# A change to a kernel

A Trainium2 kernel in Tile for eight cores. Each change is traced through the code before it is run; then its result is given, and at the end why.

## The inputs

From the reference program:

~~~python
kernel_name = 'mk_pixart_seq_d2_seqx_r4_7b0447'
~~~

The reference program's inputs, by name, type and shape, before any split over the cores:

~~~text
x: bfloat16 [8, 112, 256]
ctx_1024: bfloat16 [8, 375, 256]
cond_1024: bfloat16 [8, 256]
L0_xcond_Wq: bfloat16 [256, 256]
L0_xcond_bq: bfloat16 [256]
L0_xcond_Wkv: bfloat16 [256, 512]
L0_xcond_bkv: bfloat16 [512]
L0_xcond_Wp: bfloat16 [256, 256]
L0_xcond_bp: bfloat16 [256]
L0_xcond_Wss_q: bfloat16 [256, 512]
L0_xcond_bss_q: bfloat16 [512]
L0_xcond_Wss_kv: bfloat16 [256, 512]
L0_xcond_bss_kv: bfloat16 [512]
L1_xcond_ada_w: bfloat16 [256, 1536]
L1_xcond_ada_b: bfloat16 [1536]
L1_xcond_qkv_w: bfloat16 [256, 768]
L1_xcond_qkv_b: bfloat16 [768]
L1_xcond_self_o_w: bfloat16 [256, 256]
L1_xcond_self_o_b: bfloat16 [256]
L1_xcond_norm2_g: bfloat16 [256]
L1_xcond_norm2_b: bfloat16 [256]
L1_xcond_q_w: bfloat16 [256, 256]
L1_xcond_q_b: bfloat16 [256]
L1_xcond_kv_w: bfloat16 [256, 512]
L1_xcond_kv_b: bfloat16 [512]
L1_xcond_cross_o_w: bfloat16 [256, 256]
L1_xcond_cross_o_b: bfloat16 [256]
L1_xcond_mlp_w1: bfloat16 [256, 1024]
L1_xcond_mlp_b1: bfloat16 [1024]
L1_xcond_mlp_w2: bfloat16 [1024, 256]
L1_xcond_mlp_b2: bfloat16 [256]
~~~

## The kernel

This version passes the check below.

~~~python
from concourse import mybir, bass
ACT = mybir.ActivationFunctionType
ALU = mybir.AluOpType
ET = mybir.EngineType
F32 = mybir.dt.float32
F32R = mybir.dt.float32r
BF = mybir.dt.bfloat16
I32 = mybir.dt.int32
T = 112
C = 256
KP = [128, 128, 119]
NH = 16
L_MIN = 1e-30
L_MAX = 1e35
FILL = {0: 4400, 16: 224, 18: 48, 28: 992}
D = 16
def input_shard_spec():
    b = ("core_a", "core_b", "hbm")
    return {"x": (b, None, None), "ctx_1024": (b, None, None), "cond_1024": (b, None)}
def kernel(tc, ins, outs):
    nc = tc.nc
    out = outs[0]
    V, A, G, PE, SP = nc.vector, nc.scalar, nc.gpsimd, nc.tensor, nc.sync
    engines = {ET.PE, ET.Activation, ET.DVE, ET.Pool, ET.SP}
    with tc.sbuf_pool(name="c", bufs=1) as c, tc.psum_pool(name="ps", bufs=1) as pp:
        res = c.tile([128, C], BF, name="res")
        with tc.manual_schedule(engines=engines):
            flag, exact = body(tc, ins, c, pp, res)
            bad = nc.values_load(flag[0:1, 0:1], min_val=0, max_val=1)
            with tc.If(bad > 0, preferred_fallthrough_block=False):
                exact()
        every = c.tile([128, 8, C], BF, name="every")
        H = C // 2
        with tc.collective(replica_groups=[list(range(8))], shared_outs=[every[:]], sems=2) as cc:
            n = [cc.remote_dma_broadcast_einops(every[0:T, :, h * H:(h + 1) * H], res[0:T, h * H:(h + 1) * H],
                                                remote_sem=cc.sems[h], repeat="R p f -> S p R f") for h in range(2)]
            for h in range(2):
                cc.wait_inc(cc.sems[h], n[h], acquire=[every[:]])
        nc.sync.dma_start(out=out[:, :, :].rearrange("b t c -> t b c"), in_=every[0:T])
def body(tc, ins, c, pp, res):
    nc = tc.nc
    V, A, G, SP = nc.vector, nc.scalar, nc.gpsimd, nc.sync
    def sb(name, shape, dt=BF):
        return c.tile(shape, dt, name=name)
    def sc(dt=F32):
        return pp.tile([128, 2, 512] if dt == F32 else [128, 2, 1024], dt, name="sc", tag="sc", bufs=2)
    def bank(tag, dt=F32):
        return pp.tile([128, 512] if dt == F32 else [128, 1024], dt, name=tag, tag=tag)
    def misc(dt=F32):
        return bank("misc", dt)
    def wt(key, name, lo=0, hi=None, kt=2):
        n = (hi or ins[key].shape[1]) - lo
        t = sb(name, [128, kt, n])
        return t, ins[key][:, lo:lo + n].rearrange("(k p) n -> p k n", p=128)
    def wload(eng, *a, **kw):
        t, src = wt(*a, **kw)
        eng.dma_start(out=t[:], in_=src)
        return t
    def wload_perm(eng, key, name):
        t = sb(name, [128, 2, C])
        w = ins[key][:, :].rearrange("(hf g r) n -> hf r g n", hf=2, g=2)
        for hf in range(2):
            eng.dma_start(out=t[hf * 64:(hf + 1) * 64, :, :], in_=w[hf])
        return t
    wz = sb("wz", [128, 256])
    V.memset(wz[:].bitcast(F32), 0.0)
    spare = [None, False]
    seq = [0]
    def use_spare(bank_, fresh=0):
        spare[0], spare[1] = bank_, fresh
    def keep_clock():
        n = FILL.get(seq[0], 0)
        seq[0] += 1
        while n > 0 and spare[0] is not None:
            k = min(n, 256)
            nc.tensor.matmul(spare[0][:, 256:256 + k], lhsT=wz[:, 0:128], rhs=wz[:, 0:k], start=spare[1] > 0, stop=True, skip_group_check=True)
            spare[1] = 0
            n -= k
        if spare[1] == 1:
            spare[1] = 0
    class Filled:
        def matmul(self, *a, **kw):
            keep_clock()
            return nc.tensor.matmul(*a, **kw)
        def transpose(self, *a, **kw):
            keep_clock()
            return nc.tensor.transpose(*a, **kw)
    PE = Filled()
    ctx = sb("ctx", [128, 3, C])
    x = sb("x", [128, C])
    condc = sb("condc", [128, 2])
    Bc0 = sb("Bc0", [128, 128])
    Bc1 = sb("Bc1", [128, 128])
    B0 = sb("B0", [128, 2 * C])
    B = sb("B", [128, 4096])
    V.memset(ctx[96:128, 2, :], 0.0)
    V.memset(Bc0[:], 0.0)
    V.memset(B0[:].bitcast(F32), 0.0)
    V.memset(Bc1[:], 0.0)
    Bc2 = sb("Bc2", [128, 128])
    V.memset(Bc2[:], 0.0)
    SP.dma_start(out=ctx[:, 0:2, :], in_=ins["ctx_1024"][0, 0:256, :].rearrange("(t p) c -> p t c", p=128))
    with nc.allow_non_contiguous_dma(reason="column load of cond"):
        A.dma_start(out=condc[:], in_=ins["cond_1024"][0, :].rearrange("(n p) -> p n", p=128))
    A.preload_act_table_set("natural_log_exp_and_others")
    A.dma_start(out=x[0:T, :], in_=ins["x"][0, :, :])
    A.dma_start(out=ctx[0:119, 2, :], in_=ins["ctx_1024"][0, 256:375, :])
    wss_kvs = wload(SP, "L0_xcond_Wss_kv", "wss_kvs", 0, 256)
    wss_q = wload(SP, "L0_xcond_Wss_q", "wss_q")
    wk0 = wload(SP, "L0_xcond_Wkv", "wk0", 0, 256)
    wq0 = wload(SP, "L0_xcond_Wq", "wq0")
    wss_kvb = wload(SP, "L0_xcond_Wss_kv", "wss_kvb", 256, 512)
    wv0 = wload(SP, "L0_xcond_Wkv", "wv0", 256, 512)
    for r, key, lo, hi in ((0, "L1_xcond_ada_b", 0, 1536), (12, "L0_xcond_bkv", 256, 512), (14, "L1_xcond_qkv_b", 512, 768),
                           (16, "L1_xcond_kv_b", 256, 512)):
        SP.dma_start(out=Bc2[r:r + (hi - lo) // 128, :], in_=ins[key][lo:hi].rearrange("(n p) -> n p", p=128))
    ada = wload(SP, "L1_xcond_ada_w", "ada")
    wp0 = wload_perm(SP, "L0_xcond_Wp", "wp0")
    qkv1 = wload(SP, "L1_xcond_qkv_w", "qkv1")
    so1 = wload_perm(SP, "L1_xcond_self_o_w", "so1")
    kv2 = wload(SP, "L1_xcond_kv_w", "kv2")
    q2 = wload(SP, "L1_xcond_q_w", "q2")
    co2 = wload_perm(SP, "L1_xcond_cross_o_w", "co2")
    w1 = wload(SP, "L1_xcond_mlp_w1", "w1")
    w2 = wload(SP, "L1_xcond_mlp_w2", "w2", kt=8)
    def chunks(dst, r, key, lo, hi):
        n = (hi - lo) // 128
        G.dma_start(out=dst[r:r + n, :], in_=ins[key][lo:hi].rearrange("(n p) -> n p", p=128))
    def row(dst, o, key, lo, hi):
        G.dma_start(out=dst[0:1, o:o + hi - lo], in_=ins[key][lo:hi].rearrange("(o n) -> o n", o=1))
    chunks(Bc0, 4, "L0_xcond_bss_kv", 0, 512)
    chunks(Bc0, 0, "L0_xcond_bss_q", 0, 512)
    ident = sb("ident", [128, 128])
    G.memset(ident[:], 0.0)
    G.affine_select(out=ident[:], in_=ident[:], compare_op=ALU.not_equal, fill=1.0, base=0,
                    pattern=[[-1, 128]], channel_multiplier=1)
    pi = sb("pi", [128, 1], I32)
    G.iota(pi[:], pattern=[[0, 1]], base=0, channel_multiplier=1)
    row(B0, 0, "L0_xcond_bq", 0, 256)
    mask = sb("mask", [128, 2], F32)
    mask2 = sb("mask2", [128, 2, T], F32)
    odd = sb("odd", [128, 1], I32)
    oddf = sb("oddf", [128, 1], F32)
    row(B0, 256, "L0_xcond_bp", 0, 256)
    r_qkv1, r_ada, r_o1, r_q2, r_v2, r_o2, r_m2, r_b1 = 0, 768, 1792, 2048, 2304, 2560, 2816, 3072
    r_g1, r_g2 = r_ada, r_ada + 768
    e0 = sb("e0", [128, 128])
    V.memset(e0[:], 0.0)
    V.memset(e0[0:1, :], 1.0)
    eps5 = sb("eps5", [128, 1], F32)
    eps6 = sb("eps6", [128, 1], F32)
    V.memset(eps5[:], 1e-5)
    V.memset(eps6[:], 1e-6)
    one0 = sb("one0", [128, 4], F32)
    V.memset(one0[:, 0:2], 1.0)
    V.memset(one0[:, 2:4], 0.0)
    hT = sb("hT", [128, 2, 128])
    OT = sb("OT", [128, 2, 128])
    h1 = sb("h1", [128, 8, 128])
    ones = sb("ones", [128, 1])
    V.memset(ones[:], 1.0)
    V.memset(hT[:, :, T:128], 0.0)
    V.memset(OT[:, :, T:128], 0.0)
    V.memset(h1[:, :, T:128], 0.0)
    Pt = [sb(f"P{i}", [128, 912]) for i in range(6)]
    for p in Pt:
        V.memset(p[:, 896:912], 0.0)
    KT0 = sb("KT0", [128, 2, 384])
    KT1 = sb("KT1", [128, 2, 128])
    KT2 = sb("KT2", [128, 2, 384])
    V.memset(KT1[:, :, T:128], 0.0)
    sel = sb("sel", [128, 2, 192])
    V.memset(sel[:], 0.0)
    Vt = [sb("V0", [128, 3, NH, 17]), sb("V1", [128, 1, NH, 17]), sb("V2", [128, 3, NH, 17])]
    for v in Vt:
        V.memset(v[:, :, :, 16:17], 1.0)
    def hd(a):
        return a.rearrange("p (h d) -> p h d", d=D)
    def ln_small(mvt, eps, n, name):
        lv = sb(name + "l", [128, 1], F32)
        r = sb(name + "r", [128, 1], F32)
        A.activation(lv[0:n, :], mvt, ACT.Ln, bias=eps[0:n, :])
        A.activation(r[0:n, :], lv[0:n, :], ACT.Exp, scale=-0.5)
        return r
    st = sb("st", [128, 4, 6], F32)
    mv = sb("mv", [128, 4, 2], F32)
    cn = sb("cn", [128, 3, C])
    ec = sb("ec", [128, 2], F32)
    silu = sb("silu", [128, 2])
    xn = sb("xn", [128, C])
    m_kv = sb("m_kv", [128, 4], F32)
    m_q = sb("m_q", [128, 4], F32)
    wk0s = sb("wk0s", [128, 2, C])
    wv0s = sb("wv0s", [128, 2, C])
    cnT = sb("cnT", [128, 2, 3, 128])
    ctT = sb("ctT", [128, 2, 3, 128])
    def ctx_tr(ps, src, t):
        for k in range(2):
            PE.transpose(ps[:, k * 128:(k + 1) * 128], src[:, t, k * 128:(k + 1) * 128], ident[:])
    def v2(ps):
        return ps[:, 0:256].rearrange("p (k n) -> p k n", k=2)
    def modcols(o, w, cols, Bc, r0, ncol):
        for j in range(ncol):
            for k in range(2):
                PE.matmul(o[:, j:j + 1], lhsT=w[:, k, cols + j * 128:cols + (j + 1) * 128], rhs=silu[:, k:k + 1],
                          start=(j == 0 and k == 0), stop=False, skip_group_check=True)
        PE.matmul(o, lhsT=Bc[:], rhs=ident[:, r0:r0 + ncol], start=False, stop=True, skip_group_check=True)
    def cnorm(t):
        V.tensor_scalar(cn[:, t, :], ctx[:, t, :], mv[:, t, 0:1], rs[t][:], op0=ALU.subtract, op1=ALU.mult)
    rs = [None] * 3
    A.activation(ec[:], condc[:], ACT.Exp, scale=-1.0)
    V.bn_stats(st[:, 0, :], ctx[:, 0, :])
    V.tensor_scalar(ec[:], ec[:], 1.0, None, op0=ALU.add)
    V.bn_stats(st[0:T, 3, :], x[0:T, :])
    V.bn_aggr(mv[:, 0, :], st[:, 0, :])
    V.tensor_scalar(odd[:], pi[:], 4, 1, op0=ALU.logical_shift_right, op1=ALU.bitwise_and)
    G.tensor_copy(oddf[:], odd[:])
    G.tensor_scalar(mask[:, 0:1], oddf[:], -0.25, 0.25, op0=ALU.mult, op1=ALU.add)
    G.tensor_scalar(mask[:, 1:2], oddf[:], 0.25, None, op0=ALU.mult)
    for e in range(2):
        G.tensor_copy(mask2[:, e, :], mask[:, e:e + 1].to_broadcast([128, T]))
    for gp in range(2):
        G.tensor_copy(sel[:, gp, 64:128], ident[:, gp * 64:(gp + 1) * 64])
    G.memset(B[:].bitcast(F32), 0.0)
    row(B, r_qkv1, "L1_xcond_qkv_b", 0, 768)
    row(B, r_ada, "L1_xcond_ada_b", 512, 1536)
    row(B, r_o1, "L1_xcond_self_o_b", 0, 256)
    chunks(Bc1, 12, "L1_xcond_norm2_g", 0, 256)
    chunks(Bc1, 14, "L1_xcond_norm2_b", 0, 256)
    row(B, r_q2, "L1_xcond_q_b", 0, 256)
    row(B, r_o2, "L1_xcond_cross_o_b", 0, 256)
    row(B, r_m2, "L1_xcond_mlp_b2", 0, 256)
    row(B, r_b1, "L1_xcond_mlp_b1", 0, 1024)
    V.reciprocal(ec[:], ec[:])
    V.bn_aggr(mv[0:T, 3, :], st[0:T, 3, :])
    V.tensor_tensor(silu[:], ec[:], condc[:], op=ALU.mult)
    rs[0] = ln_small(mv[:, 0, 1:2], eps5, 128, "c0")
    rx = ln_small(mv[0:T, 3, 1:2], eps5, T, "cx")
    mods = misc()
    use_spare(mods, 1)
    mods2 = bank("X")
    modcols(mods[:, 0:2], wss_kvs, 0, Bc0, 4, 2)
    modcols(mods2[:, 0:4], wss_q, 0, Bc0, 0, 4)
    V.bn_stats(st[:, 1, :], ctx[:, 1, :])
    cnorm(0)
    V.tensor_scalar(m_kv[:, 0:2], mods[:, 0:2], 1.0, None, op0=ALU.add)
    V.tensor_scalar(wk0s[:, 0, :], wk0[:, 0, :], m_kv[:, 0:1], None, op0=ALU.mult)
    A.activation(wk0s[:, 1, :], wk0[:, 1, :], ACT.Copy, scale=m_kv[:, 1:2])
    V.tensor_scalar(xn[0:T, :], x[0:T, :], mv[0:T, 3, 0:1], rx[0:T, :], op0=ALU.subtract, op1=ALU.mult)
    use_spare(bank("av1"), 2)
    tr0 = bank("av0", BF)
    ctx_tr(tr0, cn, 0)
    V.tensor_tensor(m_q[:], mods2[:, 0:4], one0[:], op=ALU.add)
    V.bn_aggr(mv[:, 1, :], st[:, 1, :])
    px = [bank("av1", BF), sc(BF)]
    spare[0] = None
    for k in range(2):
        PE.transpose(px[k][:, 0:T] if k == 0 else px[k][:, 0, 0:T], xn[0:T, k * 128:(k + 1) * 128], ident[0:T, 0:T])
    A.activation(cnT[:, :, 0, :], v2(tr0), ACT.Copy)
    V.tensor_scalar(hT[:, 0, 0:T], px[0][:, 0:T], m_q[:, 0:1], m_q[:, 2:3], op0=ALU.mult, op1=ALU.add)
    A.activation(hT[:, 1, 0:T], px[1][:, 0, 0:T], ACT.Identity, scale=m_q[:, 1:2], bias=m_q[:, 3:4])
    rs[1] = ln_small(mv[:, 1, 1:2], eps5, 128, "c1")
    def kmm(ps, w, c0, src, t):
        for hf in range(2):
            for k in range(2):
                PE.matmul(ps[:, hf * 128:(hf + 1) * 128], lhsT=w[:, k, c0 + hf * 128:c0 + (hf + 1) * 128], rhs=src[:, k, t, :],
                          start=(k == 0), stop=(k == 1))
    qbds = [sb(f"qbd{i}", [128, 2, 2, T]) for i in range(3)]
    qbd = qbds[0]
    def q_pre(q, brow, o, w=None, sh=None):
        for hf in range(2):
            PE.matmul(q[hf], lhsT=brow[:, o + hf * 128:o + (hf + 1) * 128], rhs=e0[:, 0:T], start=True, stop=False,
                      skip_group_check=True)
            if w is not None:
                for k in range(2):
                    PE.matmul(q[hf], lhsT=w[:, k, hf * 128:(hf + 1) * 128], rhs=sh[:, k, 0:T],
                              start=False, stop=False, skip_group_check=True)
    def q_main(q, w):
        for hf in range(2):
            for k in range(2):
                PE.matmul(q[hf], lhsT=w[:, k, hf * 128:(hf + 1) * 128], rhs=hT[:, k, 0:T],
                          start=False, stop=(k == 1), skip_group_check=True)
    def q_evac0(q):
        V.tensor_tensor(qbd[:, 0, :, :], q[0].unsqueeze(1).to_broadcast([128, 2, T]), mask2[:], op=ALU.mult)
    def q_evac1(q, eng=None):
        if eng is None:
            for e in range(2):
                A.activation(qbd[:, 1, e, :], q[1], ACT.Copy, scale=mask[:, e:e + 1])
        else:
            V.tensor_tensor(qbd[:, 1, :, :], q[1].unsqueeze(1).to_broadcast([128, 2, T]), mask2[:], op=ALU.mult)
    qfull = [None]
    def qtiles():
        qfull[0] = misc()
        return [qfull[0][:, 0:T], sc()[:, 0, 0:T]]
    kps = bank("av0")
    kmm(kps, wk0s, 0, cnT, 0)
    V.tensor_copy(KT0[:, :, 0:128], v2(kps))
    q = qtiles()
    q_pre(q, B0, 0)
    use_spare(bank("X"), 2)
    q_main(q, wq0)
    tr2 = bank("av1", BF)
    q_evac0(q)
    q_evac1(q)
    cnorm(1)
    V.bn_stats(st[:, 2, :], ctx[:, 2, :])
    V.bn_aggr(mv[:, 2, :], st[:, 2, :])
    rs[2] = ln_small(mv[:, 2, 1:2], eps5, 128, "c2")
    X = None
    xstate = [True]
    def xadd(pairs):
        for l, r in pairs:
            PE.matmul(X[:, 0:C], lhsT=l, rhs=r, start=xstate[0], stop=True, skip_group_check=True)
            xstate[0] = False
    def bcast(src, name):
        t = sb(name, [128, 2, 128])
        V.tensor_copy(t[:], src.unsqueeze(2).to_broadcast([128, 2, 128]))
        return t
    O = sb("O", [128, C])
    recs = sb("recs", [128, 3, 2, 8], F32)
    lim = sb("lim", [128, 2, 48])
    flag = sb("flag", [128, 1], I32)
    cm = sb("cm", [128, 2])
    kneg = sb("kneg", [128, 2], F32)
    inv_n = sb("inv_n", [128, 1])
    V.memset(inv_n[:], 1.0 / sum(KP))
    def scores(s, KTt, kt, gp):
        for hf in range(2):
            for gi in range(2):
                g = gp * 2 + gi
                PE.matmul(s[:, gi, hf * 224:(hf + 1) * 224], lhsT=KTt[32 * g:32 * g + 32, hf, kt * 128:(kt + 1) * 128],
                          rhs=qbd[32 * g:32 * g + 32, hf, :, :].rearrange("p e t -> p (e t)"),
                          start=True, stop=True, tile_position=(32 * g, 0))
    def finish_attention(a, avs, wo, bcol, fill):
        rec = recs[:, a]
        def norm(gp):
            a3 = avs[gp][0:T, 0:136].rearrange("p (h d) -> p h d", d=17)
            V.reciprocal(rec[0:T, gp, :], a3[:, :, 16])
            V.tensor_tensor(hd(O[0:T, gp * 128:(gp + 1) * 128]), a3[:, :, 0:D],
                            rec[0:T, gp, :].unsqueeze(2).to_broadcast([T, 8, D]), op=ALU.mult)
        def tro(gp, tag):
            ps = bank(tag, BF)
            PE.transpose(ps[:, 0:T], O[0:T, gp * 128:(gp + 1) * 128], ident[0:T, 0:T])
            return ps
        norm(0)
        t0 = tro(0, "misc")
        A.activation(OT[:, 0, 0:T], t0[:, 0:T], ACT.Identity, bias=bcol[:, 0:1])
        norm(1)
        fill("t0")
        t1 = tro(1, "av0")
        V.tensor_scalar(OT[:, 1, 0:T], t1[:, 0:T], bcol[:, 1:2], None, op0=ALU.add)
        xadd([(OT[:, 0, :], wo[:, 0, :])])
        fill("t1")
        xadd([(OT[:, 1, :], wo[:, 1, :])])
        fill("end")
    def attention(a, KTt, Vtile, kps, wo, bcol, fills, lag=0):
        steps = [(kt, gp) for kt in range(len(kps)) for gp in range(2)]
        n = len(steps)
        s = {}
        avs = [None, None]
        nxt = [0]
        def sco(i):
            s[i] = sc()
            scores(s[i], KTt, *steps[i])
        def avm(i):
            kt, gp = steps[i]
            kp = kps[kt]
            if avs[gp] is None:
                avs[gp] = bank(f"av{gp}")
                if a == 0:
                    use_spare(avs[gp], 1)
            for j in range(8):
                gi, hf, e = j // 4, (j // 2) % 2, j % 2
                h = hf * 8 + (gp * 2 + gi) * 2 + e
                m = hf * 4 + gi * 2 + e
                PE.matmul(avs[gp][:, m * 17:(m + 1) * 17], lhsT=Pt[i][0:kp, j * T:j * T + 128], rhs=Vtile[0:kp, kt, h, :],
                          start=(kt == 0 and j == 0), stop=(kt == len(kps) - 1), skip_group_check=True)
        def fill(k):
            for f in fills.get(k, ()):
                f()
        sco(0)
        fill("s0")
        sco(1)
        fill("s1")
        for i, (kt, gp) in enumerate(steps):
            kp = kps[kt]
            A.activation(Pt[i][0:kp, 0:896].rearrange("p (g n) -> p g n", g=2), s[i][0:kp, :, 0:448], ACT.Exp)
            if i + 2 < n:
                sco(i + 2)
            fill(i)
            top = i if i == n - 1 or not lag else i - 1 if i == n - 2 else i - lag
            while nxt[0] <= top:
                avm(nxt[0])
                nxt[0] += 1
        fill("av")
        finish_attention(a, avs, wo, bcol, fill)
    def layer_norm(li, mid=None, act=True):
        st = sb(f"lst{li}", [128, 6], F32)
        mv = sb(f"lmv{li}", [128, 2], F32)
        V.bn_stats(st[0:T, :], X[0:T, 0:C])
        V.bn_aggr(mv[0:T, :], st[0:T, :])
        r = ln_small(mv[0:T, 1:2], eps6, T, f"ln{li}")
        xc = sb(f"xc{li}", [128, C], F32R)
        V.tensor_scalar(xc[0:T, :], X[0:T, 0:C], mv[0:T, 0:1], None, op0=ALU.subtract)
        dg = sb(f"dg{li}", [128, T], F32R)
        V.tensor_scalar(dg[0:T, :], identf[0:T, 0:T], r[0:T, :], None, op0=ALU.mult)
        if mid:
            mid(r)
        use_spare(X)
        p0, p1 = bank("av0"), bank("av1")
        for k, p in ((0, p0), (1, p1)):
            PE.matmul(p[:, 0:T], lhsT=xc[0:T, k * 128:(k + 1) * 128], rhs=dg[0:T, :], start=True, stop=True)
        V.tensor_copy(hT[:, 0, 0:T], p0[:, 0:T])
        if act:
            A.activation(hT[:, 1, 0:T], p1[:, 0:T], ACT.Copy)
        else:
            V.tensor_copy(hT[:, 1, 0:T], p1[:, 0:T])
    def vmm(o, w, c0, src, t):
        for k in range(2):
            PE.matmul(o, lhsT=src[:, k, t, :], rhs=w[:, k, c0:c0 + C], start=(k == 0), stop=(k == 1))
    identf = sb("identf", [128, 128], F32)
    shc0 = sb("shc0", [128, 2])
    bcols = sb("bcols", [128, 6], F32)
    bn = sb("bn", [128, 6])
    bps = {}
    def bias_part1():
        ps = bps[0] = misc()
        PE.matmul(ps[:, 0:6], lhsT=Bc2[:], rhs=ident[:, 12:18], start=True, stop=False, skip_group_check=True)
        for i, (w, c0, sh) in enumerate(((wv0, 0, shc0), (qkv1, 512, shc1))):
            for hf in range(2):
                for k in range(2):
                    PE.matmul(ps[:, i * 2 + hf:i * 2 + hf + 1], lhsT=w[:, k, c0 + hf * 128:c0 + (hf + 1) * 128], rhs=sh[:, k:k + 1],
                              start=False, stop=(k == 1), skip_group_check=True)
        V.tensor_copy(bn[:], ps[:, 0:6])
    def bias_part2():
        ps = bps[0]
        bv = bn[:].rearrange("p (i h) -> p h i", h=2)
        for gp in range(2):
            for hf in range(2):
                PE.matmul(ps[:, 16 + gp * 3:19 + gp * 3], lhsT=sel[:, gp, 64 - hf * 64:192 - hf * 64], rhs=bv[:, hf, :],
                          start=(gp == 0 and hf == 0), stop=(hf == 1), skip_group_check=True)
        V.tensor_copy(bcols[:], ps[:, 16:22])
    def l0_t1():
        tr1 = bank("X", BF)
        use_spare(misc(), 2)
        ctx_tr(tr1, cn, 1)
        V.tensor_copy(cnT[:, :, 1, :], v2(tr1))
        cnorm(2)
    def l0_k1():
        kps1 = bank("X")
        kmm(kps1, wk0s, 0, cnT, 1)
        V.tensor_copy(KT0[:, :, 128:256], v2(kps1))
    def l0_k2():
        ctx_tr(tr2, cn, 2)
        V.tensor_copy(cnT[:, :, 2, :], v2(tr2))
    def l0_k2b():
        use_spare(bank("av1"), 2)
        kps2 = bank("av0")
        kmm(kps2, wk0s, 0, cnT, 2)
        V.tensor_copy(KT0[:, :, 256:384], v2(kps2))
    def l0_mods():
        ps = misc()
        modcols(ps[:, 0:2], wss_kvb, 0, Bc0, 6, 2)
        V.tensor_copy(shc0[:], ps[:, 0:2])
    def l0_wv():
        for k in range(2):
            V.tensor_scalar(wv0s[:, k, :], wv0[:, k, :], m_kv[:, k:k + 1], None, op0=ALU.mult)
    def l0_v(t, tag):
        ps = bank(tag)
        vmm(ps[:, 0:C], wv0s, 0, cnT, t)
        V.tensor_copy(Vt[0][:, t, :, 0:D], hd(ps[:, 0:C]))
    def l0_x():
        nonlocal X
        X = bank("X")
        use_spare(X, 1)
        xadd([(ident[0:T, :], x[0:T, :]), (e0[:], B0[:, 256:512])])
    m_msa = sb("m_msa", [128, 4], F32)
    qkv1s = sb("qkv1s", [128, 2, 768])
    sh1 = sb("sh1", [128, 2, 128])
    cmod = sb("cmod", [128, 16], F32)
    shc1 = sb("shc1", [128, 2])
    def msa():
        ps = misc()
        modcols(ps[:, 0:4], ada, 0, Bc2, 0, 4)
        V.tensor_copy(m_msa[:, 0:2], ps[:, 0:2])
        V.tensor_scalar(m_msa[:, 2:4], ps[:, 2:4], 1.0, None, op0=ALU.add)
        V.tensor_copy(shc1[:], ps[:, 0:2])
        V.tensor_copy(sh1[:], m_msa[:, 0:2].unsqueeze(2).to_broadcast([128, 2, 128]))
    def msa_w():
        for k in range(2):
            V.tensor_scalar(qkv1s[:, k, :], qkv1[:, k, :], m_msa[:, 2 + k:3 + k], None, op0=ALU.mult)
    q2s = sb("q2s", [128, 2, C])
    sh2 = sb("sh2", [128, 2, 128])
    def cross_consts():
        ps = sc()[:, 0, :]
        PE.matmul(ps[:, 4:8], lhsT=Bc1[:], rhs=ident[:, 12:16], start=True, stop=True, skip_group_check=True)
        for k in range(2):
            for t in range(3):
                PE.matmul(ps[:, 8 + k:9 + k], lhsT=ctx[:, t, k * 128:(k + 1) * 128], rhs=inv_n[:], start=False, stop=(t == 2),
                          skip_group_check=True)
        V.tensor_copy(cmod[:, 0:4], ps[:, 4:8])
        V.tensor_copy(cm[:], ps[:, 8:10])
    def key_mean():
        ps = sc()[:, 0, :]
        for hf in range(2):
            for k in range(2):
                PE.matmul(ps[:, hf:hf + 1], lhsT=kv2[:, k, hf * 128:(hf + 1) * 128], rhs=cm[:, k:k + 1],
                          start=(hf == 0 and k == 0), stop=(k == 1), skip_group_check=True)
        V.tensor_scalar(kneg[:], ps[:, 0:2], -1.0, None, op0=ALU.mult)
    def cross_cast():
        V.tensor_copy(sh2[:], cmod[:, 2:4].unsqueeze(2).to_broadcast([128, 2, 128]))
        for k in range(2):
            G.tensor_scalar(q2s[:, k, :], q2[:, k, :], cmod[:, k:k + 1], None, op0=ALU.mult)
    siluB = sb("siluB", [128, 2, 128])
    gate1 = sb("gate1", [128, C])
    gate2 = sb("gate2", [128, C])
    so1g = sb("so1g", [128, 2, C])
    def gate(ps, c0, r):
        PE.matmul(ps, lhsT=e0[:], rhs=B[:, r:r + C], start=True, stop=False)
        for k in range(2):
            PE.matmul(ps, lhsT=siluB[:, k, :], rhs=ada[:, k, c0:c0 + C], start=False, stop=(k == 1))
    def consts():
        V.tensor_copy(identf[:], ident[:])
        V.tensor_copy(siluB[:], silu[:].unsqueeze(2).to_broadcast([128, 2, 128]))
    def ct_tr():
        ps = sc(BF)
        for k in range(2):
            for t in range(3):
                PE.transpose(ps[:, k, t * 128:(t + 1) * 128], ctx[:, t, k * 128:(k + 1) * 128], ident[:])
        return ps
    def ct_evac(ps):
        A.activation(ctT[:].rearrange("p k t n -> p k (t n)"), ps[:, :, 0:384], ACT.Copy)
    def gate1_mm():
        ps = bank("av0")
        gate(ps[:, 0:C], 512, r_g1)
        return ps
    def gate1_evac(ps):
        A.activation(gate1[:], ps[:, 0:C], ACT.Copy)
        for k in range(2):
            G.tensor_tensor(so1g[:, k, :], so1[:, k, :], gate1[:], op=ALU.mult)
        G.tensor_tensor(B[0:1, r_o1:r_o1 + C], B[0:1, r_o1:r_o1 + C], gate1[0:1, :], op=ALU.mult)
    attention(0, KT0, Vt[0], KP, wp0, bcols[:, 0::3], {
        "s0": [l0_t1],
        "s1": [l0_k1, l0_k2, l0_mods, l0_wv],
        0: [l0_k2b, msa],
        1: [lambda: l0_v(0, "X")],
        2: [bias_part1, lambda: l0_v(1, "X")],
        3: [bias_part2, lambda: l0_v(2, "misc"), consts, msa_w],
        "av": [l0_x],
        "t0": [cross_consts],
        "t1": [key_mean],
        "end": [cross_cast],
    }, lag=3)
    qbd = qbds[1]
    q = qtiles()
    use_spare(qfull[0], 1)
    q_pre(q, B, r_qkv1, qkv1, sh1)
    g1p = gate1_mm()
    ctp = ct_tr()
    layer_norm(1, mid=lambda r: gate1_evac(g1p))
    ct_evac(ctp)
    q_main(q, qkv1s)
    def k1():
        for hf in range(2):
            ps = bank(f"av{hf}")
            for k in range(2):
                PE.matmul(ps[:, 0:T], lhsT=qkv1s[:, k, 256 + hf * 128:256 + (hf + 1) * 128], rhs=hT[:, k, 0:T],
                          start=(k == 0), stop=(k == 1))
            A.activation(KT1[:, hf, 0:T], ps[:, 0:T], ACT.Copy)
    k1()
    q_evac0(q)
    q_evac1(q, V)
    def v1():
        ps = misc()
        for k in range(2):
            PE.matmul(ps[:, 0:C], lhsT=hT[:, k, :], rhs=qkv1s[:, k, 512:768], start=(k == 0), stop=(k == 1))
        V.tensor_copy(Vt[1][:, 0, :, 0:D], hd(ps[:, 0:C]))
    k2ps = {}
    def k2_mm():
        ps = sc()
        for hf in range(2):
            for k in range(2):
                PE.matmul(ps[:, hf, 0:384], lhsT=kv2[:, k, hf * 128:(hf + 1) * 128],
                          rhs=ctT[:, k, :, :].rearrange("p t n -> p (t n)"), start=(k == 0), stop=(k == 1))
        return ps
    def k2_evac(ps):
        for hf in range(2):
            A.activation(KT2[:, hf, :], ps[:, hf, 0:384], ACT.Identity, bias=kneg[:, hf:hf + 1])
    m_mlp = sb("m_mlp", [128, 4], F32)
    sh3 = sb("sh3", [128, 2, 128])
    w1s = sb("w1s", [128, 2, 1024])
    w2g = sb("w2g", [128, 8, C])
    gps = {}
    def mlp_gate():
        ps = bank("av0")
        gate(ps[:, 0:C], 1280, r_g2)
        modcols(ps[:, 256:260], ada, 768, Bc2, 6, 4)
        gps[0] = ps
    def mlp_gate_evac():
        ps = gps[0]
        V.tensor_copy(m_mlp[:, 0:2], ps[:, 256:258])
        V.tensor_scalar(m_mlp[:, 2:4], ps[:, 258:260], 1.0, None, op0=ALU.add)
        V.tensor_copy(gate2[:], ps[:, 0:C])
    def mlp_prep1():
        V.tensor_copy(sh3[:], m_mlp[:, 0:2].unsqueeze(2).to_broadcast([128, 2, 128]))
        for k in range(2):
            V.tensor_scalar(w1s[:, k, :], w1[:, k, :], m_mlp[:, 2 + k:3 + k], None, op0=ALU.mult)
    def mlp_prep2():
        for k in range(8):
            (G if k > 3 else V).tensor_tensor(w2g[:, k, :], w2[:, k, :], gate2[:], op=ALU.mult)
        G.tensor_tensor(B[0:1, r_m2:r_m2 + C], B[0:1, r_m2:r_m2 + C], gate2[0:1, :], op=ALU.mult)
    def o1_bias():
        xadd([(e0[:], B[:, r_o1:r_o1 + C])])
    attention(1, KT1, Vt[1], [T], so1g, bcols[:, 1::3], {
        "s1": [v1],
        "av": [o1_bias],
    })
    qbd = qbds[2]
    def v2_mm(t, tag):
        ps = bank(tag)
        vmm(ps[:, 0:C], kv2, 256, ctT, t)
        V.tensor_copy(Vt[2][:, t, :, 0:D], hd(ps[:, 0:C]))
    q = qtiles()
    use_spare(qfull[0], 1)
    q_pre(q, B, r_q2, q2, sh2)
    k2p = k2_mm()
    layer_norm(2, mid=lambda r: k2_evac(k2p), act=False)
    xadd([(e0[:], B[:, r_o2:r_o2 + C])])
    q_main(q, q2s)
    q_evac0(q)
    q_evac1(q, V)
    hp = []
    def hs(j):
        return hp[j // 4][:, 0, (j % 4) * T:(j % 4 + 1) * T]
    def mlp_pre(lo, hi):
        if not hp:
            hp.extend([sc(), sc()])
        if hi == 8:
            use_spare(hp[1][:, 1, :])
        for j in range(lo, hi):
            PE.matmul(hs(j), lhsT=B[:, r_b1 + j * 128:r_b1 + (j + 1) * 128], rhs=e0[:, 0:T],
                      start=(j % 4 == 0), stop=False, skip_group_check=True)
            for k in range(2):
                PE.matmul(hs(j), lhsT=w1[:, k, j * 128:(j + 1) * 128], rhs=sh3[:, k, 0:T],
                          start=False, stop=False, skip_group_check=True)
    attention(2, KT2, Vt[2], KP, co2, bcols[:, 2::3], {
        "s1": [lambda: v2_mm(0, "misc"), lambda: v2_mm(1, "av1"), mlp_gate],
        0: [mlp_gate_evac, lambda: v2_mm(2, "misc")],
        1: [mlp_prep1],
        2: [mlp_prep2],
        "av": [lambda: mlp_pre(0, 1)],
        "t0": [lambda: mlp_pre(1, 2)],
        "end": [lambda: mlp_pre(2, 8)],
    }, lag=2)
    xh = sb("xh", [128, C // 2], F32)
    dummy = sb("dummy", [128, 1], F32)
    layer_norm(3, mid=lambda r: A.activation(dummy[0:T, :], r[0:T, :], ACT.Gelu_apprx_tanh), act=False)
    def mlp(mid=None):
        use_spare(hp[1][:, 1, :])
        for j in range(8):
            for k in range(2):
                PE.matmul(hs(j), lhsT=w1s[:, k, j * 128:(j + 1) * 128], rhs=hT[:, k, 0:T], start=False, stop=(k == 1), skip_group_check=True)
        if mid:
            mid[0]()
        H = C // 2
        A.activation(xh[0:T, :], X[0:T, H:C], ACT.Copy)
        Y = misc()
        for b in range(2):
            A.activation(h1[:, b * 4:(b + 1) * 4, 0:T], hp[b][:, 0, 0:448].rearrange("p (j t) -> p j t", j=4), ACT.Gelu_apprx_tanh)
            if b == 0:
                for ps, o in ((X, 0), (Y, H)):
                    PE.matmul(ps[:, 0:H], lhsT=e0[:], rhs=B[:, r_m2 + o:r_m2 + o + H], start=(o > 0), stop=True, skip_group_check=True)
            for ps, o in ((X, 0), (Y, H)):
                for j in range(b * 4, b * 4 + 4):
                    PE.matmul(ps[:, 0:H], lhsT=h1[:, j, :], rhs=w2g[:, j, o:o + H], start=False, stop=True, skip_group_check=True)
                if mid and b == 0 and o == 0:
                    mid[1]()
                if b == 1 and o == 0:
                    A.activation(res[0:T, 0:H], X[0:T, 0:H], ACT.Copy)
        V.tensor_tensor(res[0:T, H:C], Y[0:T, 0:H], xh[0:T, :], op=ALU.add)
    def guard1():
        r = recs[0:T].rearrange("p a g h -> p (a g h)")
        G.tensor_scalar(lim[0:T, 0, :], r, 1.0 / L_MAX, None, op0=ALU.is_ge)
        G.tensor_scalar(lim[0:T, 1, :], r, 1.0 / L_MIN, None, op0=ALU.is_le)
        G.tensor_tensor(lim[0:T, 0, :], lim[0:T, 0, :], lim[0:T, 1, :], op=ALU.mult)
        ps = bank("av1")
        PE.matmul(ps[0:48, 0:1], lhsT=lim[0:T, 0, :], rhs=ones[0:T, :], start=True, stop=True)
        V.tensor_scalar(lim[0:48, 1, 0:1], ps[0:48, 0:1], T - 0.5, None, op0=ALU.is_ge)
    def guard2():
        ps = bank("av0")
        PE.matmul(ps[0:1, 0:1], lhsT=lim[0:48, 1, 0:1], rhs=ones[0:48, :], start=True, stop=True)
        V.tensor_scalar(flag[0:1, :], ps[0:1, 0:1], 47.5, None, op0=ALU.is_lt)
    mlp((guard1, guard2))
    def exact():
        nonlocal X, qbd
        def attend(a, KTt, Vtile, kps, wo, bcol):
            nk = sum(kps)
            avs = [bank("av0"), bank("av1")]
            for gp in range(2):
                for j in range(8):
                    gi, hf, e = j // 4, (j // 2) % 2, j % 2
                    g = gp * 2 + gi
                    h = hf * 8 + g * 2 + e
                    m = hf * 4 + gi * 2 + e
                    ps = misc()
                    PE.matmul(ps[0:T, 0:nk], lhsT=qbds[a][32 * g:32 * g + 32, hf, e, :], rhs=KTt[32 * g:32 * g + 32, hf, 0:nk],
                              start=True, stop=True, tile_position=(32 * g, 0))
                    V.reduce_max(mx[0:T, :], ps[0:T, 0:nk], axis=mybir.AxisListType.X)
                    V.tensor_scalar(mx[0:T, :], mx[0:T, :], -1.0, None, op0=ALU.mult)
                    A.activation(Pe[0:T, 0:nk], ps[0:T, 0:nk], ACT.Exp, bias=mx[0:T, :])
                    pt = sc(BF)
                    for kt, kp in enumerate(kps):
                        PE.transpose(pt[0:kp, 0, kt * 128:kt * 128 + T], Pe[0:T, kt * 128:kt * 128 + kp], ident[0:T, 0:T])
                        V.tensor_copy(PeT[0:kp, kt, :], pt[0:kp, 0, kt * 128:kt * 128 + T])
                    for kt, kp in enumerate(kps):
                        PE.matmul(avs[gp][0:T, m * 17:(m + 1) * 17], lhsT=PeT[0:kp, kt, :], rhs=Vtile[0:kp, kt, h, :],
                                  start=(j == 0 and kt == 0), stop=(kt == len(kps) - 1), skip_group_check=True)
            finish_attention(a, avs, wo, bcol, lambda k: None)
        seq[0] = 1 << 20
        mx = sb("mx", [128, 1], F32)
        Pe = sb("Pe", [128, 384])
        PeT = sb("PeT", [128, 3, T])
        xstate[0] = True
        l0_x()
        attend(0, KT0, Vt[0], KP, wp0, bcols[:, 0::3])
        qbd = qbds[1]
        q = qtiles()
        q_pre(q, B, r_qkv1, qkv1, sh1)
        layer_norm("1e")
        q_main(q, qkv1s)
        k1()
        q_evac0(q)
        q_evac1(q, V)
        v1()
        o1_bias()
        attend(1, KT1, Vt[1], [T], so1g, bcols[:, 1::3])
        qbd = qbds[2]
        q = qtiles()
        q_pre(q, B, r_q2, q2, sh2)
        layer_norm("2e")
        xadd([(e0[:], B[:, r_o2:r_o2 + C])])
        q_main(q, q2s)
        q_evac0(q)
        q_evac1(q, V)
        attend(2, KT2, Vt[2], KP, co2, bcols[:, 2::3])
        hp.clear()
        mlp_pre(0, 8)
        layer_norm("3e")
        mlp()
    return flag, exact
~~~

## The check

Each version is built for the chip and then run in the instruction-level simulator with its race detector on. The run must end, and the outputs must be finite and agree with the reference within bounds. A version can fail by a data race, a semaphore race, a deadlock, NaN or inf, wrong values, a read of memory that it has not written, or a refusal by the build. The simulator fills memory that was never written with NaN and refuses most reads of bytes that still belong to an earlier tile. Tile gives a tile its slot at its first write; tiles of one tag take their slots in the order in which the code first writes them, while other ready work may be reordered; a deadlock over slots is found when the kernel is built. The race detector takes semaphore waits and drains, with what follows from them, as order. Queue order serves between TensorE's matmuls and transposes, except in the row-tile case below; on another engine it does not order a compute instruction's write after an earlier compute instruction's read, whatever the distance. It also counts as data races, when nothing orders them, two engines on one PSUM bank and 32-partition quadrant, reads included; two matmuls from different row tiles of one tiling mode into one bank and quadrant; and two Pool instructions in which different Q7 cores both read or both write the same 16 partitions, the cores being counted from each operand's start partition. A wait on an engine's compute instruction covers its earlier compute instructions. Most reads of SBUF or PSUM bytes last written under another tensor's name are refused, padding included.

## Change 1, to the kernel above

~~~diff
--- before.py
+++ after.py
@@ -12,7 +12,7 @@
 NH = 16
 L_MIN = 1e-30
 L_MAX = 1e35
-FILL = {0: 4400, 16: 224, 18: 48, 28: 992}
+FILL = {0: 4400, 16: 224, 18: 48, 28: 600}
 D = 16
 def input_shard_spec():
     b = ("core_a", "core_b", "hbm")
@@ -305,7 +305,6 @@
     cnorm(1)
     V.bn_stats(st[:, 2, :], ctx[:, 2, :])
     V.bn_aggr(mv[:, 2, :], st[:, 2, :])
-    rs[2] = ln_small(mv[:, 2, 1:2], eps5, 128, "c2")
     X = None
     xstate = [True]
     def xadd(pairs):
@@ -445,11 +444,13 @@
         use_spare(misc(), 2)
         ctx_tr(tr1, cn, 1)
         V.tensor_copy(cnT[:, :, 1, :], v2(tr1))
-        cnorm(2)
     def l0_k1():
         kps1 = bank("X")
         kmm(kps1, wk0s, 0, cnT, 1)
         V.tensor_copy(KT0[:, :, 128:256], v2(kps1))
+    def l0_c2():
+        rs[2] = ln_small(mv[:, 2, 1:2], eps5, 128, "c2")
+        cnorm(2)
     def l0_k2():
         ctx_tr(tr2, cn, 2)
         V.tensor_copy(cnT[:, :, 2, :], v2(tr2))
@@ -488,7 +489,7 @@
         V.tensor_copy(sh1[:], m_msa[:, 0:2].unsqueeze(2).to_broadcast([128, 2, 128]))
     def msa_w():
         for k in range(2):
-            V.tensor_scalar(qkv1s[:, k, :], qkv1[:, k, :], m_msa[:, 2 + k:3 + k], None, op0=ALU.mult)
+            G.tensor_scalar(qkv1s[:, k, :], qkv1[:, k, :], m_msa[:, 2 + k:3 + k], None, op0=ALU.mult)
     q2s = sb("q2s", [128, 2, C])
     sh2 = sb("sh2", [128, 2, 128])
     def cross_consts():
@@ -520,8 +521,8 @@
         for k in range(2):
             PE.matmul(ps, lhsT=siluB[:, k, :], rhs=ada[:, k, c0:c0 + C], start=False, stop=(k == 1))
     def consts():
-        V.tensor_copy(identf[:], ident[:])
-        V.tensor_copy(siluB[:], silu[:].unsqueeze(2).to_broadcast([128, 2, 128]))
+        G.tensor_copy(identf[:], ident[:])
+        G.tensor_copy(siluB[:], silu[:].unsqueeze(2).to_broadcast([128, 2, 128]))
     def ct_tr():
         ps = sc(BF)
         for k in range(2):
@@ -541,16 +542,17 @@
         G.tensor_tensor(B[0:1, r_o1:r_o1 + C], B[0:1, r_o1:r_o1 + C], gate1[0:1, :], op=ALU.mult)
     attention(0, KT0, Vt[0], KP, wp0, bcols[:, 0::3], {
         "s0": [l0_t1],
-        "s1": [l0_k1, l0_k2, l0_mods, l0_wv],
-        0: [l0_k2b, msa],
-        1: [lambda: l0_v(0, "X")],
-        2: [bias_part1, lambda: l0_v(1, "X")],
-        3: [bias_part2, lambda: l0_v(2, "misc"), consts, msa_w],
+        "s1": [l0_k1],
+        0: [l0_c2, l0_wv, l0_k2],
+        1: [l0_k2b, lambda: l0_v(0, "X"), l0_mods, msa, consts],
+        2: [lambda: l0_v(1, "X"), msa_w],
+        3: [lambda: l0_v(2, "X"), bias_part1],
+        4: [bias_part2],
         "av": [l0_x],
         "t0": [cross_consts],
         "t1": [key_mean],
         "end": [cross_cast],
-    }, lag=3)
+    }, lag=2)
     qbd = qbds[1]
     q = qtiles()
     use_spare(qfull[0], 1)
~~~

### Trace

1. Hunks, in order.
 - `FILL[28]` goes from 992 to 600: filler matmuls into a spare PSUM tile.
 - `rs[2] = ln_small(...)` leaves the pre-attention code, and `cnorm(2)` leaves `l0_t1`; both go into a new `l0_c2` (tiles `c2l`, `c2r`, `cn[:,2]`).
 - `msa_w` (`qkv1s`) moves from V to G.
 - `consts` (`identf`, `siluB`) moves from V to G.
 - The fill table of attention 0 is reordered, gains key 4, puts `l0_v(2)` on tag X rather than misc, and sets lag to 2.

2. Which tile do the fillers hit? Counting PE calls through `Filled`:
 - `modcols` with 2 columns is 5 calls (0–4), and with 4 columns is 9 (5–13).
 - `ctx_tr(tr0)` is 14–15, and the `px` transposes are 16–17 with the spare None.
 - `kmm` is 18–21, `q_pre` 22–23, `q_main` 24–27.
 - Call 28 is therefore the first matmul of `sco(0)`, with the spare set by `use_spare(bank("X"), 2)`.

 600 columns split as 256, 256, 88, written at `spare[0][:, 256:256 + k]`, so never past column 512. The first has start true, and nothing reads that tile. No PE call before call 28 moved, so the count still lands there. No key above 28 exists, so later `use_spare` tiles are never written and take no slot. Only the duration changes.

3. Is `rs[2]` set before each use? `cnorm(t)` reads `rs[t][:]`. The only call with t=2 is now in `l0_c2`, right after the assignment to the list `rs`. `l0_c2` runs once, in fill 0; `exact` never calls it. Its `mv[:, 2, 1:2]` is the outer `mv` (the `mv` inside `layer_norm` is local there), written by `V.bn_aggr(mv[:, 2, :], ...)` before attention. The next reader of `cn[:,2]` is `l0_k2`, later in the same fill list. The names `c2l` and `c2r` are created once.

4. Walk attention 0; the steps are (0,0),(0,1),(1,0),(1,1),(2,0),(2,1).
 - Start: `sco(0)` reads KT0 0:128. s0: `tr1` on X, giving `cnT[...,1]`. `sco(1)`. s1: `l0_k1` on X writes KT0 128:256.
 - i=0: Exp to Pt[0]; `sco(2)` reads KT0 128:256, written in s1. Fill: `l0_c2`, `l0_wv`, `l0_k2`, giving `cnT[...,2]`. top = -2.
 - i=1: Exp to Pt[1]; `sco(3)`, kt 1. Fill: `l0_k2b` writes KT0 256:384; `l0_v(0)` reads `wv0s` (fill 0) and cnT 0; mods, msa, consts. top = -1.
 - i=2: `sco(4)` reads KT0 256:384, written in fill 1. Fill: `l0_v(1)`, `msa_w`. top = 0, so `avm(0)` reads Vt[0] block 0, written in fill 1.
 - i=3: `sco(5)`. Fill: `l0_v(2)`, `bias_part1`. top = 1: `avm(1)`.
 - i=4 = n-2: fill 4 is found by `fills.get(k, ())`; `bias_part2`. top = 3: `avm(2)`, `avm(3)` read block 1, written in fill 2.
 - i=5: top = 5: `avm(4)`, `avm(5)` read block 2, written in fill 3.

 Every producer is recorded before its reader, which is what dependency tracking needs.

5. Can the slots lock?
 - X order: mods2, spare, tr1, kps1, v0, v1, v2, residual. Each is evacuated by V before the next first write.
 - misc: q[0], mods, msa, the bias tile, then `t0`. The bias tile stays live from fill 3 to fill 4, and no other misc tile is written in between.
 - av1: px[0], then `tr2` in fill 0, then `avs[1]` at `avm(1)` in i=3. `tr2` was evacuated in fill 0.
 - av0: tr0, kps, kps2 in fill 1, then `avs[0]` at `avm(0)` in i=2, after KT0 was copied.
 - sc: s0 to s5 alternate; `sco(i+2)` waits for the Exp of i, recorded just above it.

 On the one-slot tags no tile is held open across another of its tag; `sc` has `bufs=2`.

6. Can the moved Ln and Exp close a cycle between engines? A runs Exp(Pt0), then Ln, Exp for c2, then Exp(Pt1). Exp(Pt0) needs `sco(0)`, already on PE. V's `cnorm(2)` needs A's c2 result. PE's `ctx_tr(tr2)` needs `cnorm(2)`, and stands behind `sco(2)`, which needs Exp(Pt0) and V's KT0 copy from s1, itself before `cnorm(2)` on V. Exp(Pt1) needs only `sco(1)`. Every edge points backwards in program order, so there is no cycle. The table set named by `natural_log_exp_and_others` holds both functions.

7. Are the Pool operands legal? `qkv1s`, `qkv1`, `m_msa`, `identf`, `ident`, `siluB` and `silu` are all SBUF tiles; the Trainium skill's PSUM page bars Pool only from PSUM. The msa reads of `ps` stay on V. The scalar `m_msa[:, 2 + k:3 + k]` is F32 [128,1], the same form as `cmod[:, k:k + 1]` in `cross_cast`. Full 128 partitions from 0 keep every Q7 core on its own 16, so the Trainium skill's GPSIMD warning about a different core's partitions does not bite: `ident` is written and read on matching cores.

8. Are the new Pool writes ordered with others? `identf`, `siluB` and `qkv1s` are each written once, and not again in `exact`, so there is no earlier read to overwrite. Their readers are V (`dg`) and PE (`gate`, `q_main`, `k1`, `v1`), all recorded later, and Tile adds the cross-engine waits. `msa_w` waits on V's `m_msa`, recorded in fill 1. Ahead of these on G are only the bias DMAs and mask work, none of which waits on attention. `gate1_evac` comes later on G and needs `gate1`, which needs `siluB`, already done. That chain runs one way.

9. Does the bias tile stay correct? `bias_part1` needs `shc0` and `shc1`, written in fill 1, and `Bc2`. Its first matmul starts the bank. Part 2's lhsT and rhs are `sel` and `bn`; `bn` comes from V's read of columns 0:6, so the start in part 2, in the same bank, comes after that read is finished. Columns 16:22 are then copied to `bcols`, which is read first in `finish_attention`. Values are as before, and copies of 0/1 and bf16 values lose nothing on Pool.

10. Weighing: no missing producer, no overlapping slot, no illegal operand was found. The riskiest new access is `sco(4)` reading KT0 256:384 at i=2 after the c2 chain was delayed; `V.tensor_copy(KT0[:, :, 256:384], v2(kps2))`, recorded in fill 1, closes it. The second is PE's read of the Pool-written `qkv1s`, closed by `msa_w` in fill 2. The forecast is a pass.

Verdict before the run: it passes the check (chance of passing: 90 in 100).

### Result

The version passed the check.

## Why change 1 passed

A near version read memory that it had not written, or went out of bounds:

~~~text
concourse.bass_interp.WorkerFailure: Worker process crashed during simulation: 1 (exit code 1), 2 (exit code 1), 3 (exit code 1), 4 (exit code 1), 5 (exit code 1), 6 (exit code 1), 7 (exit code 1), 8 (exit code 1)
Worker 1 raised RuntimeError: Attempt to read data for psum tensor sc_849 (id: 66) accessed memory that's potentially conflicting with
- sc_800 (line 46, id: 63)
~~~

From that version to this one:

~~~diff
--- before.py
+++ after.py
@@ -13,5 +13,5 @@
 L_MIN = 1e-30
 L_MAX = 1e35
-FILL = {0: 4400, 16: 224, 18: 48, 28: 992, 235: 480, 353: 240, 355: 300}
+FILL = {0: 4400, 16: 224, 18: 48, 28: 600}
 D = 16
 def input_shard_spec():
@@ -306,5 +306,4 @@
     V.bn_stats(st[:, 2, :], ctx[:, 2, :])
     V.bn_aggr(mv[:, 2, :], st[:, 2, :])
-    rs[2] = ln_small(mv[:, 2, 1:2], eps5, 128, "c2")
     X = None
     xstate = [True]
@@ -446,9 +445,11 @@
         ctx_tr(tr1, cn, 1)
         V.tensor_copy(cnT[:, :, 1, :], v2(tr1))
-        cnorm(2)
     def l0_k1():
         kps1 = bank("X")
         kmm(kps1, wk0s, 0, cnT, 1)
         V.tensor_copy(KT0[:, :, 128:256], v2(kps1))
+    def l0_c2():
+        rs[2] = ln_small(mv[:, 2, 1:2], eps5, 128, "c2")
+        cnorm(2)
     def l0_k2():
         ctx_tr(tr2, cn, 2)
@@ -489,5 +490,5 @@
     def msa_w():
         for k in range(2):
-            V.tensor_scalar(qkv1s[:, k, :], qkv1[:, k, :], m_msa[:, 2 + k:3 + k], None, op0=ALU.mult)
+            G.tensor_scalar(qkv1s[:, k, :], qkv1[:, k, :], m_msa[:, 2 + k:3 + k], None, op0=ALU.mult)
     q2s = sb("q2s", [128, 2, C])
     sh2 = sb("sh2", [128, 2, 128])
@@ -521,6 +522,6 @@
             PE.matmul(ps, lhsT=siluB[:, k, :], rhs=ada[:, k, c0:c0 + C], start=False, stop=(k == 1))
     def consts():
-        V.tensor_copy(identf[:], ident[:])
-        V.tensor_copy(siluB[:], silu[:].unsqueeze(2).to_broadcast([128, 2, 128]))
+        G.tensor_copy(identf[:], ident[:])
+        G.tensor_copy(siluB[:], silu[:].unsqueeze(2).to_broadcast([128, 2, 128]))
     def ct_tr():
         ps = sc(BF)
@@ -542,14 +543,15 @@
     attention(0, KT0, Vt[0], KP, wp0, bcols[:, 0::3], {
         "s0": [l0_t1],
-        "s1": [l0_k1, l0_k2, l0_mods, l0_wv],
-        0: [l0_k2b, msa],
-        1: [lambda: l0_v(0, "X")],
-        2: [bias_part1, lambda: l0_v(1, "X")],
-        3: [bias_part2, lambda: l0_v(2, "misc"), consts, msa_w],
+        "s1": [l0_k1],
+        0: [l0_c2, l0_wv, l0_k2],
+        1: [l0_k2b, lambda: l0_v(0, "X"), l0_mods, msa, consts],
+        2: [lambda: l0_v(1, "X"), msa_w],
+        3: [lambda: l0_v(2, "X"), bias_part1],
+        4: [bias_part2],
         "av": [l0_x],
         "t0": [cross_consts],
         "t1": [key_mean],
         "end": [cross_cast],
-    }, lag=3)
+    }, lag=2)
     qbd = qbds[1]
     q = qtiles()
~~~

The near version broke in the filler of `keep_clock`. It writes `spare[0][:, 256:256 + k]` with `start=spare[1] > 0`, so a spare set with the default `fresh=0` is written without a start. `mlp` ends up with such a spare: `use_spare(hp[1][:, 1, :])`, half of an `sc` tile. `hs(j)` writes only `hp[..][:, 0, ...]`, so nothing under that tile's name starts the second bank.

In the near version `FILL` adds `235: 480, 353: 240, 355: 300`. Counting PE calls in its order, 235 is the first score of attention 2 and 353 the first matmul of `layer_norm(3)`, both with spare `X`, which `l0_x` had started. Call 355 is the first matmul of `mlp`, with the `hp[1]` spare. By the Trainium skill's PSUM page, a matmul without `first_mm` adds where the written bit is set. Earlier scores set it through column 447, so the filler reads an older tile's bytes. The refusal names `sc_849` and `sc_800`, which are `hp[1]` and the last scores of attention 2. The ids 63 and 66 fit: after the tile of those scores the code makes `avs[1]`, `hp[0]` and `hp[1]`. The filler is also the only access to `hp[1]` outside what its own matmuls wrote.

Here `FILL = {0: 4400, 16: 224, 18: 48, 28: 600}` has no key after 28, so that spare is never filled. The rule comes from the check and the message. The delayed `cnorm(2)` chain is kept right by `l0_k2b` in fill 1, recorded before `sco(4)`.

On a chip. No chip run of this version is shown, and a pass in the simulator leaves that open.

The trace in hindsight. Step 2 decided it: "No key above 28 exists" is what keeps the near version's fault out of this one, though the accumulate into `hp[1]` was not named as the danger. Its words "later `use_spare` tiles are never written and take no slot" are false: `avs`, `qfull[0]`, `X` and `hp[1]` are written by their own matmuls; only the unnamed `misc()` in `l0_t1` and `bank("av1")` in `l0_k2b` stay unwritten.

Step 5, "Each is evacuated by V before the next first write", is false for the X spare filled at call 28, which nothing reads. Step 8's "only the bias DMAs and mask work" leaves out the writes of `ident`, `sel` and `B` on G, which do not wait on attention either.

The other counts hold on recount. The result settles steps 5 and 6 (slots and engine cycles), and step 7's Pool operands for the build and simulator.

To carry over. When a change edits a table of filler matmuls keyed by call count, recount the calls and find which tile is the spare at each key. Where the written bit is set, a filler without a start needs bytes already written under that tile's own name.
